# A change to a kernel

A Trainium2 kernel in raw Bass. Each change is traced through the code before it is run; then its result is given, and at the end why.

## The inputs

From the reference program:

~~~python
kernel_name = 'mk_flamingo_gated_d2_seqx_r8_b286d2'
~~~

The reference program's inputs, by name, type and shape:

~~~text
x: float32 [4, 256, 128]
ctx_512: float32 [4, 512, 64]
g_xattn: float32 [2]
g_ffn: float32 [2]
L0_xattn_Wk: float32 [128, 128]
L0_xattn_bk: float32 [128]
L0_xattn_Wq: float32 [128, 128]
L0_xattn_bq: float32 [128]
L0_xattn_Wv: float32 [128, 128]
L0_xattn_bv: float32 [128]
L0_xattn_Wck: float32 [64, 128]
L0_xattn_bck: float32 [128]
L0_xattn_Wcq: float32 [128, 128]
L0_xattn_bcq: float32 [128]
L0_xattn_Wcv: float32 [64, 128]
L0_xattn_bcv: float32 [128]
L0_xattn_Wp: float32 [128, 128]
L0_xattn_bp: float32 [128]
L0_ffn_gate_w: float32 [8, 128]
L0_ffn_wi_gate: float32 [8, 512, 128]
L0_ffn_wi_up: float32 [8, 512, 128]
L0_ffn_wo: float32 [8, 128, 512]
L1_xattn_Wq: float32 [128, 128]
L1_xattn_bq: float32 [128]
L1_xattn_Wk: float32 [64, 128]
L1_xattn_bk: float32 [128]
L1_xattn_Wv: float32 [64, 128]
L1_xattn_bv: float32 [128]
L1_ffn_Wg: float32 [8, 128]
L1_ffn_bg: float32 [8]
L1_ffn_w1: float32 [8, 256, 128]
L1_ffn_w2: float32 [8, 128, 128]
~~~

## The kernel

This version passes the check below. Parts that the changes do not touch are left out, as marked.

~~~python
from contextlib import ExitStack
import concourse.bass as bass
from concourse import mybir
F32 = mybir.dt.float32
BF16 = mybir.dt.bfloat16
U32 = mybir.dt.uint32
ALU = mybir.AluOpType
ACT = mybir.ActivationFunctionType
AX = mybir.AxisListType
P = 128
BANK = 512
EPS = 1e-5
CAPACITY_FACTOR = 1.25
NEG = -1.0e30
Q_PART = (0, 0, 0, 1, 1, 2)
K_PART = (0, 1, 2, 0, 1, 0)
B_Q, B_CQ, B_K = range(3)
def flamingo_gated_kernel(nc, a, out):
    B, S, D = a["x"].shape
    SC, DC = a["ctx_512"].shape[1:]
    H = 16
    HD = D // H
    SCALE = float(HD) ** -0.5
    NT = B * S // P
    QT = S // P
    NC = B * SC // P
    CT = SC // P
    TOK = B * S
    E = a["L0_ffn_gate_w"].shape[0]
    NF0 = a["L0_ffn_wi_gate"].shape[1] // P
    NF1 = a["L1_ffn_w1"].shape[1] // 2 // P
    CAPACITY = max(int(TOK / E * CAPACITY_FACTOR), 1)
    assert D == P and QT == 2 and CT == 4 and NF1 == 1 and NF0 == 4 and E == 8 and HD == 8
    PAIR, PAR = H // 2, 2
    ROWS = HD * len(Q_PART)
    ROWS_M = ROWS + 3
    QW = 2 * S
    KW = S + SC
    XW = QW + KW
    HA = HD + 1
    QUAD = 4
    NPT = 2 * 3 * QUAD
    RING = 3
    ctx = ExitStack()
    with ctx:
        def sb(name, shape, dt=F32):
            return ctx.enter_context(nc.sbuf_tensor(name, shape, dt))
        def sem(name):
            return ctx.enter_context(nc.semaphore(name))
# ... lines 50 to 53 left out
        w_v = sb("w_v", [P, D])
        w_p = sb("w_p", [P, D])
        w_ck = sb("w_ck", [DC + 1, D])
        w_cv = sb("w_cv", [DC + 1, D])
        w1_q = sb("w1_q", [P, D])
        w1_k = sb("w1_k", [DC + 1, D])
        w1_v = sb("w1_v", [DC + 1, D])
        w_perm = sb("w_perm", [P, 4, D])
        b_perm = sb("b_perm", [3, D])
        b_rows = sb("b_rows", [3, D])
        b1_row = sb("b1_row", [1, D])
        b_col = sb("b_col", [P, 3])
        b1_col = sb("b1_col", [P, 1])
        b_v = sb("b_v", [DC + 1, D])
        b_p = sb("b_p", [P, D])
        b_g = sb("b_g", [P, E])
        gates = sb("gates", [P, 4])
        tanh_g = sb("tanh_g", [P, 4])
        gw_rows = sb("gw_rows", [E, 2, D])
        gw_t = sb("gw_t", [P, 2, E])
        ident = sb("ident", [P, P])
# ... lines 75 to 85 left out
        h_t = sb("h_t", [P, TOK])
        c_t = sb("c_t", [DC + 1, NC * P])
        qk = sb("qk", [P, 2, XW])
        qk_r = sb("qk_r", [P, 2, XW])
        parts = sb("parts", [P, B, 3, XW], BF16)
        qcat = sb("qcat", [P, RING, PAR, PAIR, QW], BF16)
        kcat = sb("kcat", [P, RING, PAIR, KW], BF16)
        v_aug = sb("v_aug", [P, NT + NC, H, HA])
        N_P_PARTS = RING * 3 * XW // (2 * BANK)
        N_P_MORE = NPT - 2 * (2 * XW // BANK) - N_P_PARTS
        p_more = sb("p_more", [P, N_P_MORE * BANK])
        p_slots = [x.rearrange("p (s n) -> p s n", n=BANK)[:, i, :]
                   for x, m in ((qk[:, :, :].rearrange("p s n -> p (s n)"), 2 * XW // BANK),
                                (qk_r[:, :, :].rearrange("p s n -> p (s n)"), 2 * XW // BANK),
                                (parts[:, 0:RING].rearrange("p b c n -> p (b c n)")[:, 0:N_P_PARTS * 2 * BANK]
                                 .bitcast(F32), N_P_PARTS),
                                (p_more[:, :], N_P_MORE)) for i in range(m)]
# ... lines 103 to 106 left out
        nmax_t = sb("nmax_t", [2 * PAR * 3 * PAIR // 2, 2, S], BF16)
        o_sb = sb("o_sb", [P, 2, 2 * QT, QUAD, HA])
        o_rec = sb("o_rec", [P, 2, 2 * QT, QUAD])
        o_n = sb("o_n", [P, 2, 2 * QT, QUAD, HD])
        y_sb, y_t = h_sb, h_t
        x1_sb = sb("x1_sb", [P, NT, D])
        c_sb = x1_sb[:, :, :].rearrange("p t (u d) -> p (t u) d", d=DC)
        lg = sb("lg", [P, NT, E])
        top = sb("top", [P, NT, 8])
# ... lines 116 to 125 left out
        NRAW = 2
        def q_place(slot, first, n):
            return qcat[:, slot].rearrange("p a b n -> p (a b n)").bitcast(F32)[:, first:first + n]
        def k_place(slot, first, n):
            return kcat[:, slot].rearrange("p b n -> p (b n)").bitcast(F32)[:, first:first + n]
# ... lines 131 to 143 left out
        psum = ctx.enter_context(nc.psum_tensor("psum", [P, 8 * BANK], F32))
        def bank(i, n=1):
            return psum[:, i * BANK:(i + n) * BANK]
        in_x = sem("in_x")
        in_ctx = sem("in_ctx")
        in_w = sem("in_w")
        in_late = sem("in_late")
        consts = sem("consts")
        zero_in = [sem(f"zero_in{n}") for n in range(RING)]
        ones_in = [sem(f"ones_in{n}") for n in range(RING)]
        perm_in = sem("perm_in")
        tanh_in = sem("tanh_in")
        stats_in = [sem(f"stats_in{i}") for i in range(4)]
        rstd_in = [sem(f"rstd_in{i}") for i in range(4)]
        h_in = [sem(f"h_in{i}") for i in range(4)]
        job_done = sem("job_done")
        job_act = sem("job_act")
        job_dve = sem("job_dve")
        high_in = sem("high_in")
        rest_in = sem("rest_in")
        mid_in = sem("mid_in")
        parts_in = sem("parts_in")
        cat_in = [sem(f"cat_in{n}") for n in range(B)]
        cat_pool = sem("cat_pool")
        s1_full = sem("s1_full")
        s1_free = sem("s1_free")
        split_in = sem("split_in")
        mrow_in = [sem(f"mrow_in{n}") for n in range(2 * B)]
        s2_full = sem("s2_full")
        p_in = sem("p_in")
        masked = sem("masked")
        pv_done = sem("pv_done")
        ot_in = sem("ot_in")
        o_full = sem("o_full")
        o_clear = sem("o_clear")
        o_taken = sem("o_taken")
        rec_in = sem("rec_in")
        y_in = sem("y_in")
# ... lines 182 to 212 left out
        sc1_full = sem("sc1_full")
        nm1_in = sem("nm1_in")
        p1_in = sem("p1_in")
        p1t_full = sem("p1t_full")
        p1t_in = sem("p1t_in")
        o1_full = sem("o1_full")
        stored = sem("stored")
        dve_step = sem("dve_step")
        act_step = sem("act_step")
        pool_step = sem("pool_step")
        def linker(eng, s):
            count = [0]
            def link(ins):
                count[0] += 1
                ins.then_inc(s, 1)
                eng.wait_ge(s, count[0])
            return link
        jobs = [("ct", i, "act") for i in range(NC // 4)] + [("bias", 0, "act")]
        for b in range(B):
            jobs += [("xt", b // 2, "dve")] * (b % 2 == 0)
            jobs += [("q", b, "act"), ("k", b, "act"), ("ck", b, "act"), ("v", b, "act"), ("cv", b, "act")]
        def job_at(kind, index):
            return [j for j, (k, i, _) in enumerate(jobs) if (k, i) == (kind, index)][0]
        def taken_count(j):
            return sum(e == jobs[j][2] for _, _, e in jobs[:j + 1])
        def wait_taken(eng, j):
            eng.wait_ge(job_dve if jobs[j][2] == "dve" else job_act, taken_count(j))
        NPART = 2 * B
        PP = PAIR // 2
        def units_of(part):
            first = PP * (part % 2)
            u = [("cross", part, t, pair) for t in range(QT) for pair in range(first, first + PP)]
            u += [("late", part, 1, g) for g in range(first // 2, (first + PP) // 2)]
            return u + [("early", part, 0, first // 4)]
        TURN_LAG = 3
        N1 = len(units_of(0))
        pass1 = []
        for n in range(NPART):
            u = units_of(n)
            if n:
# ... lines 253 to 255 left out
        turn_at = {u[1]: i for i, u in enumerate(pass1) if u[0] == "turn"}
        split_after = {b: max(i for i, u in enumerate(pass1) if u[0] != "turn" and u[1] == b)
                       for b in range(NPART)}
        LEAD = N1 + 9
        def pass1_before(head):
            return min(len(pass1), LEAD + -(-head * (N1 + 1) // (H // 2)))
        NHEAD = B * H
        def q_cols(kind):
            return kind * S
        def k_cols(kind):
            return kind * S
        NHT = TOK // BANK
        TPH = BANK // P
        def expert_weights(layer, e):
            if layer == 0:
                return [a["L0_ffn_wi_gate"][e].rearrange("(n f) d -> f n d", f=P),
                        a["L0_ffn_wi_up"][e].rearrange("(n f) d -> f n d", f=P),
                        a["L0_ffn_wo"][e].rearrange("d (n f) -> d n f", f=P)]
            return [a["L1_ffn_w1"][e, 0:P, :].unsqueeze(1), a["L1_ffn_w1"][e, P:2 * P, :].unsqueeze(1),
                    a["L1_ffn_w2"][e].unsqueeze(1)]
        def nf_of(layer):
            return NF0 if layer == 0 else NF1
        def tr_jobs(layer):
            if layer == 0:
                return [[(m, n) for n in range(NF0)] for m in range(3)]
            return [[(m, 0) for m in range(3)]]
        block = ctx.enter_context(nc.Block())
        def experts_of(layer):
            nf = nf_of(layer)
            units = [(e, s, f) for e in range(E) for s in range(NHT) for f in range(nf)]
            lag = 2 if layer == 0 else 1
            down_after = {}
            trans_after = {}
            per = NHT * nf
            nj = len(tr_jobs(layer))
            for n in range(E * NHT):
                down_after.setdefault(min((n + 1) * nf - 1 + lag, len(units) - 1), []).append(n)
            for e in range(1, E):
                for j in range(nj):
                    at = (e - 1) * per + (3 + j if layer == 0 else 1)
                    trans_after.setdefault(at, []).append((e, j))
            return units, down_after, trans_after, nj
        O_BANK, OT_BANK = 6, 7
        TAKE_AT = 1
        N_CONSTS = 8
        COUNT_AFTER = 1
        KV1_BANK = [2, 3, 4, 5, 6, 7, 2, 3]
        N_IN_LATE = 11
        N_IN_W = 14
        ORDER = [experts_of(layer) for layer in range(2)]
        def lay_out(eng, b, groups, laid):
            for par, r in groups:
                half = slice(64 * par, 64 * par + 64)
                rows = slice(64 * par + HD * r, 64 * par + HD * (r + 1))
                eng.dma_start(qcat[rows, b % RING, par], parts[half, b, Q_PART[r], 0:QW]).then_inc(laid, 16)
                eng.dma_start(kcat[rows, b % RING], parts[half, b, K_PART[r], QW:XW]).then_inc(laid, 16)
            if b >= RING:
                for par in range(PAR):
                    other = slice(64 * (1 - par), 64 * (1 - par) + 3)
                    eng.dma_start(qcat[64 * par + ROWS:64 * par + ROWS_M, b % RING, par],
                                  qcat[other, b % RING, par]).then_inc(laid, 16)
        GROUPS = [(par, r) for par in range(PAR) for r in range(len(Q_PART))]
        SPLIT_DVE = 2
        N_POOL = 4
        def wait_laid(eng, b):
            if b == 0:
                eng.wait_ge(cat_pool, 32 * N_POOL)
            eng.wait_ge(cat_in[b], 32 * (len(GROUPS) - (N_POOL if b == 0 else 0)) + (16 * PAR if b >= RING else 0))
        @block.sync
        def _(sp):
            sp.dma_start(x_sb[:, :, :], a["x"].rearrange("b (t p) d -> p (b t) d", p=P)).then_inc(in_x, 16)
            sp.dma_start(c_sb[:, :, :], a["ctx_512"].rearrange("b (t p) d -> p (b t) d", p=P)).then_inc(in_ctx, 16)
            for b in range(RING):
                sp.wait_ge(parts_in, b + 1)
                sp.wait_ge(zero_in[b], 2)
                lay_out(sp, b, GROUPS[:len(GROUPS) - N_POOL] if b == 0 else GROUPS, cat_in[b])
            count = [0]
            def load(dst, src):
                sp.dma_start(dst, src).then_inc(in_late, 16)
                count[0] += 1
            load(w_p[:, :], a["L0_xattn_Wp"])
            load(b_p[:, :], a["L0_xattn_bp"].partition_broadcast(P))
            load(gw_rows[:, 0, :], a["L0_ffn_gate_w"])
            load(gw_rows[:, 1, :], a["L1_ffn_Wg"])
            load(b_g[:, :], a["L1_ffn_bg"].partition_broadcast(P))
            load(w1_q[:, :], a["L1_xattn_Wq"])
            load(b1_row[:, :], a["L1_xattn_bq"].unsqueeze(0))
            for w, n in ((w1_k, "k"), (w1_v, "v")):
                load(w[0:DC, :], a["L1_xattn_W" + n])
                load(w[DC:DC + 1, :], a["L1_xattn_b" + n].unsqueeze(0))
            assert count[0] == N_IN_LATE, count[0]
            for n in range(NPART):
                sp.wait_ge(s1_free, turn_at[n] + 1)
                for kind in range(2):
                    for par in range(PAR):
                        r = 3 * PP * (PAR * kind + par)
                        dst = qcat[64 * par + ROWS:64 * par + ROWS_M, n // 2 % RING, par]
                        sp.dma_start(dst[:, PP * (n % 2):PP * (n % 2 + 1), kind * S:kind * S + S],
                                     nmax_t[r:r + 3 * PP, n % 2, :]).then_inc(mrow_in[n], 16)
                if n == 2:
                    sp.wait_ge(s2_full, 3 * H)
                    sp.wait_ge(parts_in, B)
                    lay_out(sp, B - 1, GROUPS, cat_in[B - 1])
                if n == 4:
                    sp.wait_ge(s2_full, 3 * H * 2)
                    for e in range(NRAW):
                        for m, w in enumerate(expert_weights(0, e)):
                            sp.dma_start(raw[:, e, m, :, :], w).then_inc(raw_in[0][e], 16)
            for layer in range(2):
                nj = len(tr_jobs(layer))
                for e in range(NRAW if layer == 0 else 0, E):
                    if layer == 1 and e < NRAW:
                        sp.wait_ge(tr_full[0], len(tr_jobs(0)) * (E - NRAW + e + 1))
                    else:
                        sp.wait_ge(tr_full[layer], nj * (e - NRAW + 1))
                    for m, w in enumerate(expert_weights(layer, e)):
                        sp.dma_start(raw[:, e % NRAW, m, 0:nf_of(layer), :], w).then_inc(raw_in[layer][e % NRAW], 16)
            out_v = out.rearrange("b (t p) d -> p (b t) d", p=P)
            for s in range(NHT):
                sp.wait_ge(x4_in, s + 1)
                sp.dma_start(out_v[:, s * TPH:(s + 1) * TPH, :], x_sb[:, s * TPH:(s + 1) * TPH, :]).then_inc(stored, 16)
            sp.wait_ge(stored, 16 * NHT)
        @block.gpsimd
        def _(pool):
            link = linker(pool, pool_step)
            made = [0]
            def const(ins):
                made[0] += 1
                ins.then_inc(consts, 1)
                pool.wait_ge(consts, made[0])
# ... lines 386 to 389 left out
            const(pool.memset(half_neg[:, :], -0.5))
            const(pool.memset(c_t[DC:DC + 1, :], 1.0))
            const(pool.tensor_copy(ident_b[:, :], ident[:, :]))
            def lay_ones(slot):
                pool.wait_ge(zero_in[slot], 2)
                for par in range(PAR):
                    r = 64 * par + ROWS
                    pool.dma_start(kcat[r:r + 3, slot], ones_b[0:3 * PAIR, :]).then_inc(ones_in[slot], 16)
            pool.memset(kcat[:, 0], 0.0).then_inc(zero_in[0], 1)
            lay_ones(0)
            def rstd(i):
                pool.wait_ge(stats_in[i], NT)
                link(pool.tensor_scalar(ln_rstd[:, :], ln_mv[:, :, 1], EPS, None, ALU.add))
                pool.tensor_tensor(ln_rstd[:, :], ln_rstd[:, :], half_neg[:, :], ALU.pow).then_inc(rstd_in[i], 1)
            rstd(0)
            link(pool.memset(mask_b[:, :], 0.0))
            const(pool.affine_select(out=mask_b[:, :], in_=mask_b[:, :], pattern=[[-1, P]], compare_op=ALU.is_ge,
                                     fill=NEG, base=0, channel_multiplier=1))
            const(pool.affine_select(out=upto_b[:, :], in_=ones_b[:, 0:P], pattern=[[1, P]], compare_op=ALU.is_ge,
                                     fill=0.0, base=0, channel_multiplier=-1))
            const(pool.iota(iota_e[:, :], pattern=[[1, E]], base=0, channel_multiplier=0,
                            allow_small_or_imprecise_dtypes=True))
            const(pool.memset(v_aug[:, :, :, HD:HA], 1.0))
            pool.wait_ge(parts_in, 1)
            lay_out(pool, 0, GROUPS[len(GROUPS) - N_POOL:], cat_pool)
            pool.memset(qcat[:, 2], 0.0).then_inc(zero_in[2], 1)
            pool.memset(kcat[:, 2], 0.0).then_inc(zero_in[2], 1)
            for slot in range(1, RING):
                lay_ones(slot)
            for b in range(SPLIT_DVE, B):
                pool.wait_ge(high_in, b + 1)
                pool.wait_ge(rest_in, b)
                pool.wait_ge(parts_in, SPLIT_DVE)
                pool.tensor_tensor(qk_r[:, b % 2, :], qk[:, b % 2, :], parts[:, b, 0, :],
                                   ALU.subtract).then_inc(rest_in, 1)
            for b in range(SPLIT_DVE, B):
                pool.wait_ge(mid_in, b - SPLIT_DVE + 1)
                pool.tensor_tensor(parts[:, b, 2, :], qk_r[:, b % 2, :], parts[:, b, 1, :],
                                   ALU.subtract).then_inc(parts_in, 1)
            pool.wait_ge(in_late, 16 * N_IN_LATE)
            pool.wait_ge(tanh_in, 1)
            link(pool.tensor_scalar(bp_g[:, :], b_p[:, :], tanh_g[:, 0:1], None, ALU.mult))
            pool.tensor_tensor(x1_sb[:, :, :], x_sb[:, :, :], bp_g[:, :].unsqueeze(1).to_broadcast([P, NT, D]),
                               ALU.add).then_inc(xb_in, 1)
            def normalise(n):
                pool.wait_ge(rec_in, n + 1)
                link(pool.tensor_tensor(o_n[:, n % 2].rearrange("p k h d -> p (k h) d"),
                                        o_sb[:, n % 2].rearrange("p k h d -> p (k h) d")[:, :, 0:HD],
                                        o_rec[:, n % 2].rearrange("p k h -> p (k h)").unsqueeze(2)
                                        .to_broadcast([P, 2 * QT * QUAD, HD]), ALU.mult))
                b, at = n // (H // QUAD), n % (H // QUAD) * QUAD * HD
                pool.tensor_tensor(y_sb[:, QT * b:QT * (b + 1), at:at + QUAD * HD],
                                   o_n[:, n % 2, 0:QT].rearrange("p t h d -> p t (h d)"),
                                   o_n[:, n % 2, QT:2 * QT].rearrange("p t h d -> p t (h d)"),
                                   ALU.add).then_inc(y_in, 1)
            for head in range(NHEAD):
                pool.wait_ge(p_in, 3 * head + 1)
                diag = p_slots[(3 * head) % NPT].rearrange("p (c q) -> p c q", q=P)[:, 0:3:2, :]
                pool.affine_select(out=diag, in_=diag, pattern=[[0, 2], [1, P]], compare_op=ALU.is_ge, fill=0.0,
                                   base=0, channel_multiplier=-1).then_inc(masked, 1)
                if head % QUAD == QUAD - 1 and head >= 3 * QUAD:
                    normalise(head // QUAD - 3)
            normalise(NHEAD // QUAD - 3)
            normalise(NHEAD // QUAD - 2)
            normalise(NHEAD // QUAD - 1)
            for i in range(1, 4):
                rstd(i)
        @block.scalar
        def _(act):
            link = linker(act, act_step)
            count = [0]
            def load(dst, src):
                act.dma_start(dst, src).then_inc(in_w, 16)
                count[0] += 1
            load(w_ck[0:DC, :], a["L0_xattn_Wck"])
            load(w_ck[DC:DC + 1, :], a["L0_xattn_bck"].unsqueeze(0))
            load(w_cv[0:DC, :], a["L0_xattn_Wcv"])
            load(w_cv[DC:DC + 1, :], a["L0_xattn_bcv"].unsqueeze(0))
            load(w_q[:, :], a["L0_xattn_Wq"])
            load(w_cq[:, :], a["L0_xattn_Wcq"])
            load(w_k[:, :], a["L0_xattn_Wk"])
            for c, name in ((B_Q, "bq"), (B_CQ, "bcq"), (B_K, "bk")):
                load(b_rows[c:c + 1, :], a["L0_xattn_" + name].unsqueeze(0))
            load(w_v[:, :], a["L0_xattn_Wv"])
            load(b_v[DC:DC + 1, :], a["L0_xattn_bv"].unsqueeze(0))
            load(gates[:, 0:2], a["g_xattn"].partition_broadcast(P))
            load(gates[:, 2:4], a["g_ffn"].partition_broadcast(P))
            assert count[0] == N_IN_W, count[0]
            act.wait_ge(in_w, 16 * N_IN_W)
            act.activation(tanh_g[:, :], gates[:, :], ACT.Tanh).then_inc(tanh_in, 1)
            for j, (kind, i, engine) in enumerate(jobs):
                if engine != "act":
                    continue
                act.wait_ge(job_done, j + 1)
                if kind in ("q", "k", "ck") and i >= 2:
                    act.wait_ge(rest_in, i - 1)
                src, dst = bank(j % 8), qk[:, i % 2, :]
                if kind == "ct":
                    act.activation(c_t[0:DC, i * BANK:(i + 1) * BANK], src[0:DC, :], ACT.Copy).then_inc(job_act, 1)
                elif kind == "bias":
                    act.activation(b_col[:, :], src[:, 0:3], ACT.Copy).then_inc(job_act, 1)
                elif kind == "q":
                    act.wait_ge(job_act, taken_count(job_at("bias", 0)))
                    act.activation(dst[:, 0:S], src[:, 0:S], ACT.Identity, bias=b_col[:, B_Q:B_Q + 1])
                    act.activation(dst[:, S:QW], src[:, S:QW], ACT.Identity,
                                   bias=b_col[:, B_CQ:B_CQ + 1]).then_inc(job_act, 1)
                elif kind == "k":
                    act.activation(dst[:, QW:QW + S], src[:, 0:S], ACT.Identity,
                                   bias=b_col[:, B_K:B_K + 1]).then_inc(job_act, 1)
                elif kind == "v":
                    act.activation(v_aug[:, QT * i:QT * (i + 1), :, 0:HD],
                                   src[:, 0:QT * D].rearrange("p (t h d) -> p t h d", t=QT, h=H),
                                   ACT.Copy).then_inc(job_act, 1)
                elif kind == "cv":
                    act.activation(v_aug[:, NT + CT * i:NT + CT * (i + 1), :, 0:HD],
                                   src.rearrange("p (t h d) -> p t h d", t=CT, h=H), ACT.Copy).then_inc(job_act, 1)
                else:
                    act.activation(dst[:, QW + S:XW], src[:, :], ACT.Copy).then_inc(job_act, 1)
                    if i >= SPLIT_DVE:
                        act.wait_ge(job_act, taken_count(j))
                        act.activation(parts[:, i, 0, :], dst, ACT.Copy).then_inc(high_in, 1)
            for b in range(SPLIT_DVE, B):
                act.wait_ge(rest_in, b + 1)
                act.activation(parts[:, b, 1, :], qk_r[:, b % 2, :], ACT.Copy).then_inc(mid_in, 1)
            def take_values(n):
                act.wait_ge(pv_done, n + 1)
                if n >= 1:
                    act.wait_ge(o_full, n)
                act.activation(ot_sb[:, :], bank(O_BANK), ACT.Copy).then_inc(ot_in, 1)
            act.wait_ge(parts_in, B)
            for u in range(3 * NHEAD):
                head, w = u // 3, (S + P if u % 3 == 0 else BANK)
                if u == 2 * (2 * XW // BANK):
                    for n in range(RING):
                        wait_laid(act, n)
                act.wait_ge(s2_full, u + 1)
                if u >= NPT and u % (3 * QUAD) == 0:
                    act.wait_ge(pv_done, u // (3 * QUAD) - 1)
                act.activation(p_slots[u % NPT][:, 0:w], bank(4 + u % 2)[:, 0:w], ACT.Exp,
                               scale=SCALE).then_inc(p_in, 1)
                if u % (3 * QUAD) == TAKE_AT and u > 2 * 3 * QUAD:
                    take_values(u // (3 * QUAD) - 2)
            take_values(NHEAD // QUAD - 2)
            take_values(NHEAD // QUAD - 1)
            act.wait_ge(yt_full, 1)
            act.activation(y_t[:, 0:BANK], bank(0), ACT.Copy).then_inc(yt_act, 1)
            def take_ht(i):
                act.wait_ge(ht_full[i], 1)
                act.activation(h_t[:, 0:BANK], bank(0), ACT.Copy).then_inc(ht_act[i], 1)
            def experts(layer):
                units, _, trans_after, nj = ORDER[layer]
                take_ht(1 + 2 * layer)
                act.wait_ge(gap_in[layer], 1)
                act.activation(e_gap[:, :], gap[:, :], ACT.Exp).then_inc(e_gap_in[layer], 1)
                def take_weights(e, j):
                    k = nj * e + j
                    act.wait_ge(tr_full[layer], k + 1)
                    if e >= 2:
                        act.wait_ge(dn_full[layer], NHT * (e - 1))
                    w = tr_jobs(layer)[j]
                    if layer == 0:
                        dst = w_t[:, e % 2, w[0][0], :]
                        act.activation(dst, bank(k % 2), ACT.Copy).then_inc(wt_in[layer], 1)
                    else:
                        dst = w_t[:, e % 2, :, 0:P]
                        src = bank(k % 2)[:, 0:3 * P].rearrange("p (m f) -> p m f", m=3)
                        act.activation(dst, src, ACT.Copy).then_inc(wt_in[layer], 1)
                for j in range(nj):
                    take_weights(0, j)
# ... lines 559 to 566 left out
            for j in range(2 * B):
                act.wait_ge(kv1_full, j + 1)
                src = bank(KV1_BANK[j])
                if j < B:
                    act.activation(k1_t[:, j * BANK:(j + 1) * BANK], src, ACT.Copy).then_inc(kv1_act, 1)
                else:
                    dst = v1[:, CT * (j - B):CT * (j - B + 1), :]
                    act.activation(dst, src.rearrange("p (t d) -> p t d", t=CT), ACT.Copy).then_inc(kv1_act, 1)
            take_ht(2)
            for s in range(NHT):
# ... lines 577 to 587 left out
        def _(dve):
            link = linker(dve, dve_step)
            def permute_weights():
                dve.wait_ge(in_w, 16 * N_IN_W)
                for dst, src in ((w_perm[:, 0, :], w_q), (w_perm[:, 1, :], w_cq), (w_perm[:, 2, :], w_k),
                                 (w_perm[0:DC + 1, 3, :], w_ck), (b_perm[:, :], b_rows)):
                    dve.tensor_copy(dst.rearrange("k (par d pair) -> k par d pair", pair=PAIR, par=PAR),
                                    src[:, :].rearrange("k (pair par d) -> k par d pair", pair=PAIR, par=PAR))\
                       .then_inc(perm_in, 1)
# ... lines 597 to 610 left out
            def zero(slot):
                dve.memset(qcat[:, slot], 0.0).then_inc(zero_in[slot], 1)
                if slot:
                    dve.memset(kcat[:, slot], 0.0).then_inc(zero_in[slot], 1)
            zero(0)
            norm(0, x_sb, in_x, {0: 16})
            for j, (kind, i, engine) in enumerate(jobs):
                if kind == "xt":
                    dve.wait_ge(job_done, j + 1)
                    dve.tensor_copy(h_t[:, i * BANK:(i + 1) * BANK], bank(j % 8)).then_inc(job_dve, 1)
                elif kind == "cv" and i < SPLIT_DVE:
                    dve.wait_ge(job_act, taken_count(job_at("ck", i)))
                    dve.tensor_copy(parts[:, i, 0, :], qk[:, i, :]).then_inc(high_in, 1)
                    dve.wait_ge(high_in, i + 1)
                    dve.tensor_tensor(qk_r[:, i, :], qk[:, i, :], parts[:, i, 0, :],
                                      ALU.subtract).then_inc(rest_in, 1)
                    dve.wait_ge(rest_in, i + 1)
                    link(dve.tensor_copy(parts[:, i, 1, :], qk_r[:, i, :]))
                    dve.tensor_tensor(parts[:, i, 2, :], qk_r[:, i, :], parts[:, i, 1, :],
                                      ALU.subtract).then_inc(parts_in, 1)
            zero(1)
            def split_max(n):
                dve.wait_ge(s1_free, split_after[n] + 1)
                whole = nmax[:, n % 2].rearrange("p t k (r q) -> p t (k r) q", q=PP)
                part = [nmax_p[:, n % 2, :, :, i, :] for i in range(3)]
                link(dve.tensor_copy(part[0], whole))
                link(dve.tensor_tensor(nmax_r[:, :, :, :], whole, part[0], ALU.subtract))
                link(dve.tensor_copy(part[1], nmax_r[:, :, :, :]))
                dve.tensor_tensor(part[2], nmax_r[:, :, :, :], part[1], ALU.subtract).then_inc(split_in, 1)
            def take_sums(n):
                dve.wait_ge(o_full, n + 1)
                if n >= 2:
                    dve.wait_ge(y_in, n - 1)
                dve.tensor_copy(o_sb[:, n % 2], bank(OT_BANK).rearrange("p (k h c) -> p k h c", k=2 * QT, h=QUAD)
                                [:, :, :, 0:HA]).then_inc(o_taken, 1)
                dve.wait_ge(o_taken, n + 1)
                dve.reciprocal(o_rec[:, n % 2].rearrange("p k h -> p (k h)"),
                               o_sb[:, n % 2].rearrange("p k h d -> p (k h) d")[:, :, HD]).then_inc(rec_in, 1)
            dve.wait_ge(job_done, len(jobs))
            for j in range(len(jobs) - 8, len(jobs)):
                wait_taken(dve, j)
            dve.memset(bank(O_BANK), 0.0).then_inc(o_clear, 1)
            sums_after = {}
            for n in range(NHEAD // QUAD):
                at = min(pass1_before(QUAD * (n + 2) + 1) + 1, len(pass1) - 1)
                sums_after.setdefault(at, []).append(n)
            for i, u in enumerate(pass1):
# ... lines 658 to 687 left out
            def take_ht(i):
                dve.wait_ge(ht_full[i], 2)
                dve.tensor_copy(h_t[:, BANK:TOK], bank(1)).then_inc(ht_dve[i], 1)
            def choose(layer):
# ... lines 692 to 695 left out
                else:
                    link(dve.tensor_tensor(lg[:, :, :], src, b_g[:, :].unsqueeze(1).to_broadcast([P, NT, E]), ALU.add))
                for t in range(NT):
                    ins = dve.max(top[:, t, :], lg[:, t, :])
# ... lines 700 to 719 left out
            def combine(layer):
                if layer == 0:
                    dve.wait_ge(count_full, 1)
                    flat = "p k t e -> p (k t e)"
                    link(dve.tensor_scalar(fits[:, :, :, :].rearrange(flat), bank(7)[:, 0:2 * NT * E],
                                           float(CAPACITY) + 0.5, None, ALU.is_le))
                    link(dve.tensor_tensor(pick[:, :, :, :].rearrange(flat), pick[:, :, :, :].rearrange(flat),
                                           fits[:, :, :, :].rearrange(flat), ALU.mult))
                link(dve.tensor_tensor(comb[:, :, :], pick[:, 0, :, :], pick[:, 1, :, :], ALU.add))
            def experts(layer, x, x_out, x_out_in):
# ... lines 730 to 746 left out
                for i, (e, s, f) in enumerate(units):
                    n = NHT * e + s
                    dve.wait_ge(sg_in[layer], i + 1)
                    if f == 0 and n >= 2:
                        dve.wait_ge(dn_full[layer], n - 1)
                    dve.tensor_tensor(hh[:, n % 2, f, :], bank(3 + 2 * (i % 2)), sg[:, i % 2, :],
# ... lines 753 to 769 left out
            def max1(t):
                dve.wait_ge(sc1_full, t + 1)
                dve.tensor_reduce(s1_nmax[:, t:t + 1], bank(t % 2), AX.X, ALU.max, negate=True).then_inc(nm1_in, 1)
# ... lines 773 to 789 left out
        def _(pe):
            pe.wait_ge(consts, 4)
            for j, (kind, i, engine) in enumerate(jobs):
                if j >= 8:
                    wait_taken(pe, j - 8)
                dst = bank(j % 8)
                if kind == "xt":
                    for t in range(4 * i, 4 * i + 4):
                        pe.wait_ge(h_in[0], t + 1)
                        ins = pe.transpose(dst[:, (t % 4) * P:(t % 4 + 1) * P], h_sb[:, t, :], ident[:, :])
                elif kind == "ct":
                    pe.wait_ge(in_ctx, 16)
                    for t in range(4 * i, 4 * i + 4):
                        ins = pe.transpose(dst[0:DC, (t % 4) * P:(t % 4 + 1) * P], c_sb[:, t, :], ident[:, :])
                elif kind == "bias":
                    pe.wait_ge(in_w, 16 * N_IN_W)
                    pe.wait_ge(perm_in, 5)
                    ins = pe.transpose(dst[:, 0:3], b_perm[:, :], ident[0:3, 0:3])
                elif kind == "q":
                    if i % 2 == 0:
                        wait_taken(pe, job_at("xt", i // 2))
                    for c in range(2):
                        ins = pe.matmul(dst[:, c * S:(c + 1) * S], w_perm[:, c, :],
# ... lines 813 to 816 left out
                elif kind == "ck":
                    if i == 0:
                        for k in range(NC // 4):
                            wait_taken(pe, job_at("ct", k))
                    ins = pe.matmul(dst, w_perm[0:DC + 1, 3, :],
                                    c_t[:, i * SC:(i + 1) * SC], start=True, stop=True)
                elif kind == "v":
                    for t in range(QT):
                        tok = (QT * i + t) * P
                        pe.matmul(dst[:, t * P:(t + 1) * P], h_t[:, tok:tok + P], w_v[:, :],
                                  start=True, stop=False)
                        ins = pe.matmul(dst[:, t * P:(t + 1) * P], c_t[DC:DC + 1, 0:P], b_v[DC:DC + 1, :],
                                        start=False, stop=True)
                else:
# ... lines 831 to 834 left out
                ins.then_inc(job_done, 1)
            for j in range(len(jobs) - 8, len(jobs)):
                wait_taken(pe, j)
            def masked_scores(dst, q, k, width):
                pe.matmul(dst, q, k, start=True, stop=False, skip_group_check=True)
                return pe.matmul(dst[:, width - P:width], ident_b[:, :], mask_b[:, :], start=False, stop=True,
                                 skip_group_check=True)
            def pass1_unit(i):
# ... lines 843 to 855 left out
                b = part // 2
                if kind == "cross" and t == 0 and g == 0:
                    wait_laid(pe, b)
                    if b < RING:
                        pe.wait_ge(ones_in[b], 16 * PAR)
                for par in range(PAR):
                    q, k = qcat[:, b % RING, par], kcat[:, b % RING]
                    dst = bank(first + par)
                    if kind == "cross":
# ... lines 865 to 875 left out
            def scores2(head, part):
                b, h = head // H, head % H
                u = 3 * head + part
                if u >= 2:
                    pe.wait_ge(p_in, u - 1)
                if head % (H // 2) == 0 and part == 0:
                    pe.wait_ge(mrow_in[head // (H // 2)], 16 * 2 * PAR)
                dst, q, k = bank(4 + u % 2), qcat[:, b % RING, h % 2, h // 2, :], kcat[:, b % RING, h // 2, :]
                if part == 0:
                    pe.matmul(dst[:, 0:S], k[:, 0:P], q[:, 0:S], start=True, stop=True)
                    ins = pe.matmul(dst[:, S:S + P], k[:, P:S], q[:, P:S], start=True, stop=True)
                else:
                    for c in range(2):
                        key = S + (2 * (part - 1) + c) * P
                        ins = pe.matmul(dst[:, c * S:(c + 1) * S], k[:, key:key + P], q[:, S:QW],
                                        start=True, stop=True)
                ins.then_inc(s2_full, 1)
            def values(n, r):
                if r == 0:
                    if n >= 1:
                        pe.wait_ge(ot_in, n)
                    pe.wait_ge(masked, QUAD * (n + 1))
                if r == 2:
                    pe.wait_ge(p_in, 3 * QUAD * (n + 1))
                for j in range(QUAD):
                    head = QUAD * n + j
                    b, h = head // H, head % H
                    if r < 2:
                        p = p_slots[(3 * head) % NPT][:, (0 if r == 0 else S):(S if r == 0 else S + P)]
                        cols, v = slice(r * P, S), QT * b + r
                    else:
                        c = r - 2
                        p = p_slots[(3 * head + 1 + c // 2) % NPT][:, (c % 2) * S:(c % 2 + 1) * S]
                        cols, v = slice(S, 2 * S), NT + CT * b + c
                    ins = pe.matmul(bank(O_BANK)[32 * j:32 * j + HA, cols], v_aug[:, v, h, :], p,
                                    start=r in (0, 2), stop=r in (1, ROUNDS - 1), skip_group_check=True)
                if r == ROUNDS - 1:
                    ins.then_inc(pv_done, 1)
            def turn_values(n):
                pe.wait_ge(ot_in, n + 1)
                if n >= 1:
                    pe.wait_ge(o_taken, n)
                for k in range(2 * QT):
                    ins = pe.transpose(bank(OT_BANK)[:, k * P:(k + 1) * P], ot_sb[:, k * P:(k + 1) * P], ident[:, :])
                ins.then_inc(o_full, 1)
            ROUNDS = 2 + CT
            NG = NHEAD // QUAD
            pe.wait_ge(consts, N_CONSTS)
            pe.wait_ge(o_clear, 1)
            done = 0
            for u in range(3 * QUAD * (NG + 1)):
                n, k = u // (3 * QUAD), u % (3 * QUAD)
                if u % 3 == 0:
                    while done < pass1_before(u // 3):
                        pass1_unit(done)
                        done += 1
                if n < NG:
                    scores2(u // 3, u % 3)
                if n >= 2 and k == 3:
                    turn_values(n - 2)
                if n >= 1 and k % 2 == 1:
                    values(n - 1, k // 2)
            turn_values(NG - 1)
            pe.wait_ge(in_late, 16 * N_IN_LATE)
            pe.wait_ge(p_in, 3 * NHEAD)
            for layer in range(2):
                pe.transpose(bank(4)[:, layer * E:(layer + 1) * E], gw_rows[:, layer, :], ident[0:E, 0:E])
            pe.transpose(bank(4)[:, 2 * E:2 * E + 1], b1_row[:, :], ident[0:1, 0:1]).then_inc(gw_full, 1)
            pe.wait_ge(s1_free, len(pass1))
            for s in range(NHT):
                for t in range(TPH):
                    pe.wait_ge(y_in, H // QUAD * ((s * TPH + t) // QT + 1))
                    ins = pe.transpose(bank(s)[:, t * P:(t + 1) * P], y_sb[:, s * TPH + t, :], ident[:, :])
                ins.then_inc(yt_full, 1)
            for s in range(NHT):
                pe.wait_ge([yt_act, yt_dve][s], 1)
                for t in range(TPH):
                    tok = (s * TPH + t) * P
                    ins = pe.matmul(bank(2 + s)[:, t * P:(t + 1) * P], y_t[:, tok:tok + P], w_p[:, :],
                                    start=True, stop=True)
                ins.then_inc(proj_full, 1)
            def transpose_h(i):
                for s in range(NHT):
                    for t in range(TPH):
                        pe.wait_ge(h_in[i], s * TPH + t + 1)
                        ins = pe.transpose(bank(s)[:, t * P:(t + 1) * P], h_sb[:, s * TPH + t, :], ident[:, :])
                    ins.then_inc(ht_full[i], 1)
                pe.wait_ge(ht_act[i], 1)
                pe.wait_ge(ht_dve[i], 1)
            def experts(layer):
# ... lines 966 to 973 left out
                def transpose_weights(e, j):
                    k = nj * e + j
                    if j == 0:
                        pe.wait_ge(raw_in[layer][e % NRAW], 48 * (e // NRAW + 1))
                    if k >= 2:
                        pe.wait_ge(wt_in[layer], k - 1)
                    for c, (m, f) in enumerate(tr_jobs(layer)[j]):
                        ins = pe.transpose(bank(k % 2)[:, c * P:(c + 1) * P], raw[:, e % NRAW, m, f, :], ident[:, :])
                    ins.then_inc(tr_full[layer], 1)
                def go_down(n):
                    e, s = n // NHT, n % NHT
                    pe.wait_ge(wt_in[layer], nj * (e + 1))
                    pe.wait_ge(hh_in[layer], nf * (n + 1))
                    if n >= 2:
                        pe.wait_ge(dn_taken[layer], n - 1)
                    for t in range(TPH):
                        for f in range(nf):
                            ins = pe.matmul(bank(6 + n % 2)[:, t * P:(t + 1) * P], hh[:, n % 2, f, t * P:(t + 1) * P],
                                            w_t[:, e % 2, 2, f * P:(f + 1) * P], start=(f == 0), stop=(f == nf - 1))
                    ins.then_inc(dn_full[layer], 1)
                for j in range(nj):
                    transpose_weights(0, j)
                for i, (e, s, f) in enumerate(units):
                    if s == 0 and f == 0:
                        pe.wait_ge(wt_in[layer], nj * e + (2 if layer == 0 else 1))
                    if i >= 2:
# ... lines 1000 to 1003 left out
                    ins.then_inc(gu_full[layer], 1)
                    if i == COUNT_AFTER and layer == 0:
                        pe.wait_ge(pick_in, 1)
                        dst = bank(7)[:, 0:2 * NT * E].rearrange("p (k t e) -> p k t e", k=2, t=NT)
# ... lines 1008 to 1017 left out
            for j in range(2 * B):
# ... lines 1019 to 1025 left out
                if j < B:
                    ins = pe.matmul(dst, w1_k[:, :], c_t[:, j * SC:(j + 1) * SC], start=True, stop=True)
                else:
                    for c in range(CT):
                        tok = (CT * (j - B) + c) * P
                        ins = pe.matmul(dst[:, c * P:(c + 1) * P], c_t[:, tok:tok + P], w1_v[:, :],
                                        start=True, stop=True)
                ins.then_inc(kv1_full, 1)
            transpose_h(2)
            pe.wait_ge(kv1_act, 2 * B)
            for s in range(NHT):
                pe.matmul(bank(4 + s), w1_q[:, :], h_t[:, s * BANK:(s + 1) * BANK],
                          start=True, stop=True).then_inc(q1_full, 1)
            pe.wait_ge(q1_act, NHT)
            def scores1(t):
                if t >= 2:
                    pe.wait_ge(p1_in, t - 1)
                b = t // QT
                pe.matmul(bank(t % 2), q1_t[:, t * P:(t + 1) * P], k1_t[:, b * SC:(b + 1) * SC],
                          start=True, stop=True).then_inc(sc1_full, 1)
# ... lines 1046 to 1063 left out
_INS = ['x', 'ctx_512', 'g_xattn', 'g_ffn', 'L0_xattn_Wk', 'L0_xattn_bk', 'L0_xattn_Wq', 'L0_xattn_bq', 'L0_xattn_Wv',
        'L0_xattn_bv', 'L0_xattn_Wck', 'L0_xattn_bck', 'L0_xattn_Wcq', 'L0_xattn_bcq', 'L0_xattn_Wcv', 'L0_xattn_bcv',
        'L0_xattn_Wp', 'L0_xattn_bp', 'L0_ffn_gate_w', 'L0_ffn_wi_gate', 'L0_ffn_wi_up', 'L0_ffn_wo', 'L1_xattn_Wq',
        'L1_xattn_bq', 'L1_xattn_Wk', 'L1_xattn_bk', 'L1_xattn_Wv', 'L1_xattn_bv', 'L1_ffn_Wg', 'L1_ffn_bg',
        'L1_ffn_w1', 'L1_ffn_w2']
def kernel(**inputs):
# ... lines 1070 to 1075 left out
    for name in _INS:
        arr = _np.ascontiguousarray(inputs[name])
        arrays[f"in_{name}_dram"] = arr
        aps[name] = nc.dram_tensor(f"in_{name}_dram", arr.shape, _mybir.dt.from_np(arr.dtype),
                                   kind="ExternalInput").ap()
    out = nc.dram_tensor("out_0_dram", inputs["x"].shape, _mybir.dt.float32, kind="ExternalOutput").ap()
# ... lines 1082 to 1085 left out
~~~

## The check

Each version is built for the chip and then run in the instruction-level simulator with its race detector on. The run must end, and the outputs must be finite and agree with the reference within bounds. A version can fail by a data race, a semaphore race, a deadlock, NaN or inf, wrong values, a read of memory that it has not written, or a refusal by the build. The simulator fills memory that was never written with NaN and refuses most reads of bytes that still belong to an earlier tile.

## Change 1, to the kernel above

~~~diff
--- before.py
+++ after.py
@@ -160,6 +160,7 @@
         job_act = sem("job_act")
         job_dve = sem("job_dve")
         high_in = sem("high_in")
+        high_act = sem("high_act")
         rest_in = sem("rest_in")
         mid_in = sem("mid_in")
         parts_in = sem("parts_in")
@@ -228,9 +229,10 @@
                 eng.wait_ge(s, count[0])
             return link
         jobs = [("ct", i, "act") for i in range(NC // 4)] + [("bias", 0, "act")]
+        jobs += [("xt", 0, "dve")]
         for b in range(B):
-            jobs += [("xt", b // 2, "dve")] * (b % 2 == 0)
             jobs += [("q", b, "act"), ("k", b, "act"), ("ck", b, "act"), ("v", b, "act"), ("cv", b, "act")]
+            jobs += [("xt", 1, "dve")] * (b == 0)
         def job_at(kind, index):
             return [j for j, (k, i, _) in enumerate(jobs) if (k, i) == (kind, index)][0]
         def taken_count(j):
@@ -296,7 +298,7 @@
                     trans_after.setdefault(at, []).append((e, j))
             return units, down_after, trans_after, nj
         O_BANK, OT_BANK = 6, 7
-        TAKE_AT = 1
+        TAKE_AT = 0
         N_CONSTS = 8
         COUNT_AFTER = 1
         KV1_BANK = [2, 3, 4, 5, 6, 7, 2, 3]
@@ -325,7 +327,7 @@
         def _(sp):
             sp.dma_start(x_sb[:, :, :], a["x"].rearrange("b (t p) d -> p (b t) d", p=P)).then_inc(in_x, 16)
             sp.dma_start(c_sb[:, :, :], a["ctx_512"].rearrange("b (t p) d -> p (b t) d", p=P)).then_inc(in_ctx, 16)
-            for b in range(RING):
+            def lay_out_first(b):
                 sp.wait_ge(parts_in, b + 1)
                 sp.wait_ge(zero_in[b], 2)
                 lay_out(sp, b, GROUPS[:len(GROUPS) - N_POOL] if b == 0 else GROUPS, cat_in[b])
@@ -333,17 +335,20 @@
             def load(dst, src):
                 sp.dma_start(dst, src).then_inc(in_late, 16)
                 count[0] += 1
-            load(w_p[:, :], a["L0_xattn_Wp"])
-            load(b_p[:, :], a["L0_xattn_bp"].partition_broadcast(P))
-            load(gw_rows[:, 0, :], a["L0_ffn_gate_w"])
-            load(gw_rows[:, 1, :], a["L1_ffn_Wg"])
-            load(b_g[:, :], a["L1_ffn_bg"].partition_broadcast(P))
-            load(w1_q[:, :], a["L1_xattn_Wq"])
-            load(b1_row[:, :], a["L1_xattn_bq"].unsqueeze(0))
-            for w, n in ((w1_k, "k"), (w1_v, "v")):
-                load(w[0:DC, :], a["L1_xattn_W" + n])
-                load(w[DC:DC + 1, :], a["L1_xattn_b" + n].unsqueeze(0))
-            assert count[0] == N_IN_LATE, count[0]
+            def load_late():
+                load(w_p[:, :], a["L0_xattn_Wp"])
+                load(b_p[:, :], a["L0_xattn_bp"].partition_broadcast(P))
+                load(gw_rows[:, 0, :], a["L0_ffn_gate_w"])
+                load(gw_rows[:, 1, :], a["L1_ffn_Wg"])
+                load(b_g[:, :], a["L1_ffn_bg"].partition_broadcast(P))
+                load(w1_q[:, :], a["L1_xattn_Wq"])
+                load(b1_row[:, :], a["L1_xattn_bq"].unsqueeze(0))
+                for w, n in ((w1_k, "k"), (w1_v, "v")):
+                    load(w[0:DC, :], a["L1_xattn_W" + n])
+                    load(w[DC:DC + 1, :], a["L1_xattn_b" + n].unsqueeze(0))
+                assert count[0] == N_IN_LATE, count[0]
+            lay_out_first(0)
+            lay_out_first(1)
             for n in range(NPART):
                 sp.wait_ge(s1_free, turn_at[n] + 1)
                 for kind in range(2):
@@ -352,6 +357,9 @@
                         dst = qcat[64 * par + ROWS:64 * par + ROWS_M, n // 2 % RING, par]
                         sp.dma_start(dst[:, PP * (n % 2):PP * (n % 2 + 1), kind * S:kind * S + S],
                                      nmax_t[r:r + 3 * PP, n % 2, :]).then_inc(mrow_in[n], 16)
+                if n == 0:
+                    lay_out_first(2)
+                    load_late()
                 if n == 2:
                     sp.wait_ge(s2_full, 3 * H)
                     sp.wait_ge(parts_in, B)
@@ -417,7 +425,7 @@
             for slot in range(1, RING):
                 lay_ones(slot)
             for b in range(SPLIT_DVE, B):
-                pool.wait_ge(high_in, b + 1)
+                pool.wait_ge(high_act, b - SPLIT_DVE + 1)
                 pool.wait_ge(rest_in, b)
                 pool.wait_ge(parts_in, SPLIT_DVE)
                 pool.tensor_tensor(qk_r[:, b % 2, :], qk[:, b % 2, :], parts[:, b, 0, :],
@@ -507,7 +515,7 @@
                     act.activation(dst[:, QW + S:XW], src[:, :], ACT.Copy).then_inc(job_act, 1)
                     if i >= SPLIT_DVE:
                         act.wait_ge(job_act, taken_count(j))
-                        act.activation(parts[:, i, 0, :], dst, ACT.Copy).then_inc(high_in, 1)
+                        act.activation(parts[:, i, 0, :], dst, ACT.Copy).then_inc(high_act, 1)
             for b in range(SPLIT_DVE, B):
                 act.wait_ge(rest_in, b + 1)
                 act.activation(parts[:, b, 1, :], qk_r[:, b % 2, :], ACT.Copy).then_inc(mid_in, 1)
@@ -527,7 +535,7 @@
                     act.wait_ge(pv_done, u // (3 * QUAD) - 1)
                 act.activation(p_slots[u % NPT][:, 0:w], bank(4 + u % 2)[:, 0:w], ACT.Exp,
                                scale=SCALE).then_inc(p_in, 1)
-                if u % (3 * QUAD) == TAKE_AT and u > 2 * 3 * QUAD:
+                if u % (3 * QUAD) == TAKE_AT and u >= 2 * 3 * QUAD:
                     take_values(u // (3 * QUAD) - 2)
             take_values(NHEAD // QUAD - 2)
             take_values(NHEAD // QUAD - 1)
@@ -919,6 +927,7 @@
                     ins = pe.transpose(bank(OT_BANK)[:, k * P:(k + 1) * P], ot_sb[:, k * P:(k + 1) * P], ident[:, :])
                 ins.then_inc(o_full, 1)
             ROUNDS = 2 + CT
+            ROUND_AT = (2, 4, 6, 8, 10, 11)
             NG = NHEAD // QUAD
             pe.wait_ge(consts, N_CONSTS)
             pe.wait_ge(o_clear, 1)
@@ -933,8 +942,8 @@
                     scores2(u // 3, u % 3)
                 if n >= 2 and k == 3:
                     turn_values(n - 2)
-                if n >= 1 and k % 2 == 1:
-                    values(n - 1, k // 2)
+                if n >= 1 and k in ROUND_AT:
+                    values(n - 1, ROUND_AT.index(k))
             turn_values(NG - 1)
             pe.wait_ge(in_late, 16 * N_IN_LATE)
             pe.wait_ge(p_in, 3 * NHEAD)
~~~

### Trace

1. The hunks in order.
 - `high_act`: a new semaphore.
 - `jobs`: the second `xt` moves, which renumbers jobs and PSUM banks.
 - `TAKE_AT` goes from 1 to 0, and its guard from `>` to `>=`; this touches `ot_sb`, bank 6 and `ot_in`.
 - Sync queue: the lay-out of b=2 and the eleven late loads move to after the n=0 row DMAs (`cat_in[2]`, `in_late`, `mrow_in`).
 - Pool waits on `high_act`; ScalarE increments it.
 - `ROUND_AT`: the rounds of `values` move to k = 2, 4, 6, 8, 10, 11.

2. Sizes. S=256, SC=512, XW=1280. With the old rule `b // 2`, literal indices 0 and 1 fit B=4. KV1_BANK has 8 = 2B entries, so B=4, TOK=1024, NHT=2, NC=16, NHEAD=64, NG=16.

3. Job order. Old: ct 0-3, bias 4, xt0 5, b0 6-10, b1 11-15, xt1 16, b2 17-21, b3 22-26. New: xt1 11, b1 12-16, the rest unchanged. Does anything read `h_t[:, 512:]` too early? The q job with i=2 (17) runs `wait_taken(pe, job_at("xt", i // 2))`, which is `job_dve` >= 2. Jobs for b=1 read columns 256 to 511, from xt0. The q0 job waits for xt0 at `job_dve` >= 1.

4. Banks after renumbering. Job 11 writes bank 3 after taken(3), ct3. Job 19 reuses bank 3 after taken(11), `job_dve` >= 2. Job 13 reuses bank 5 after taken(5), `job_dve` >= 1. `taken_count` is computed from the list, so the engines agree. The last eight jobs, 19-26, are all ScalarE's.

5. Can VectorE block there? It runs xt0, then cv0 (needs ck0, job 8, taken), then xt1 (`job_done` >= 12), then cv1. Job 11 needs `h_in[0]` up to 8, which comes from the norm before this loop; the norm's body is partly left out, but its call is unchanged and precedes the loop. ScalarE's q2 needs `rest_in` >= 1, given at cv0. There is no cycle.

6. `high_act`. VectorE gives `high_in` 1 and 2 and waits for i+1, so only its own increments meet that wait. ScalarE gives `high_act` 1 for b=2 and 2 for b=3; Pool waits `b - SPLIT_DVE + 1` = 1, 2. Each increment sits on the write of `parts[:, i, 0, :]`, which itself follows `job_act` at `taken_count(j)`, so `qk` is complete too. `rest_in` goes 1, 2 from VectorE and 3, 4 from Pool behind `rest_in` >= b. ScalarE's overwrite of `qk[:, 0]` for i=2 still waits for `rest_in` >= 1. The split removes a possible mixed increment and creates none.

7. Does the sync queue stall by moving lay-out 2? It runs lay-outs 0 and 1 (`parts_in` 1 and 2, `zero_in` 2), then waits `s1_free >= turn_at[0] + 1`. N1 = 8+2+1 = 11 and LEAD = 20. The insertion lines of turns are left out; with TURN_LAG 3 and the N1+1 pace, turn 0 lies near index 14, inside b=0's second part. TensorE issues 20 units before head 0, and of the lay-outs and ones these need only b=0's.

8. ScalarE at u=10 (2*(2560//512)=10) runs `wait_laid(act, n)` for n up to 2, so it now depends on step 7. Lay-out 2 then needs `parts_in` >= 3, from Pool after ScalarE's mid copies, which come before the exp loop. It also needs `zero_in[2]` = 2 from Pool, given earlier. VectorE's first `take_sums` is at index 20+14+1 = 35, well past turn 0, so nothing holds `s1_free` back. The u=10 wait can be met.

9. Is `parts[:, 2]` overwritten before the moved DMAs read it? Slots 0-4 lie in `qk`, 5-9 in `qk_r`, 10-20 in `parts`. The first write of slot 10 is at u=10, after `cat_in[2]` reaches 384. DMA completion is what that full count means: the Trainium skill's DMA page says only the full increment shows that the data landed.

10. Lay-out 2's consumer: part 4 starts near 11+36 = 47 and is issued near head 19; it calls `wait_laid(pe, 2)`. Slot 2's ones rows have their own DMAs and `ones_in[2]`, in rows that `lay_out` does not write.

11. Does `mrow_in[1]` come late? It follows lay-out 2 and the loads on the queue, whose only waits were met in step 8. TensorE needs it at head 8; turn 1, near index 26, is issued by head 5 (20+8=28). VectorE's reuse of `nmax_t` is in left-out lines, but the waits of the sync queue stay independent of later turns.

12. Late loads. All eleven are issued and `count` ends at 11. Waits on `in_late`: Pool `pool.wait_ge(in_late, 16 * N_IN_LATE)`, TensorE the same after `turn_values(NG - 1)`. Could Pool's wait lock? Pool has by then given its `rest_in`, `parts_in`, zeros and ones. The sync queue needs TensorE, VectorE and ScalarE only up to turn 0, none of which needs `masked`. `values(0, 0)` at u=14 needs masked >= 4, and the loads are issued without it. The targets are separate tensors with no printed earlier writer.

13. `x1_sb` shares bytes with `c_sb`. Pool writes it after `high_act` >= 2, hence after ScalarE's takes of the ct jobs, hence after TensorE's reads.

14. Rounds of values. Group 1: r=0 at u=14, r=1 at 16, r=2 at 18, then 20, 22, 23. `ROUND_AT.index(k)` gives 0..5 and ROUNDS=6, so `pv_done` comes at u=23. r=0 waits masked >= 4; r=2 waits p_in >= 12. Each start/accumulate order within a quadrant is as before: 0,1 then 2..5. The start at r=2 clears bits for the first columns, but their sum is already finished.

15. `take_values` now. u=24 gives n=0: s2_full >= 25, then pv_done >= 1, issued at TensorE step 23. TensorE's scores at 25 and 26 need p_in 24 and 25; exp 24 gives the 25th before the take. Then values(1,0) at step 26 waits ot_in >= 1, and turn_values(0) at 27 waits the same. No step needs p_in 26 before `ot_in` 1. With TAKE_AT still 1, values at 26 would also have worked.

16. Middle, u=96: take_values(6) waits pv_done 7 (step 95) and o_full 6, from turn_values(5) at step 87. It overwrites `ot_sb` only after that transpose. Bank 6 is next written by values(7,0) at step 98, after ot_in >= 7. Bank 7 still waits `o_taken`.

17. Last: u=180 takes 13, and after the loop 14 and 15 follow. values(15,0) at step 194 waits ot_in >= 15, from take 14, which needs pv_done 15 (step 191) and o_full 14 (step 183). turn_values(14) at step 195 waits the same 15; values(15) ends at 203; turn_values(15) follows. All counts are hit once.

18. Reuse of P slots. At u=12n the wait is pv_done >= n-1, so values(n-2) has ended at step 12(n-1)+11 = 12n-1. The shifted rounds stay within the group, so slots of group n-2 are free. r=1 reads masked columns after the r=0 wait.

19. Weighing. Every changed wait is met by the intended increments, and no cycle appeared. The riskiest access is the P write into `parts` at u=10 against the later lay-out of b=2, closed by `wait_laid(act, n)`; its progress rests on turn 0 being within the first 20 units. The remaining doubt is in left-out turn and VectorE lines. The forecast is a pass.

Verdict before the run: it passes the check (chance of passing: 90 in 100).

### Result

The version passed the check.

## Why change 1 passed

A near version failed with a semaphore race:

~~~text
SemaphoreRace: Activation (I-609) increments semaphore 128:high_in from 2 to 3 and is not ordered after DVE (I-1512)'s wait for it >= 2, which can be met by DVE (I-1510) (incremented it to 2) and also by this update: on hardware the wait may pass after either.
~~~

From that version to this one:

~~~diff
--- before.py
+++ after.py
@@ -161,4 +161,5 @@
         job_dve = sem("job_dve")
         high_in = sem("high_in")
+        high_act = sem("high_act")
         rest_in = sem("rest_in")
         mid_in = sem("mid_in")
@@ -425,5 +426,5 @@
                 lay_ones(slot)
             for b in range(SPLIT_DVE, B):
-                pool.wait_ge(high_in, b + 1)
+                pool.wait_ge(high_act, b - SPLIT_DVE + 1)
                 pool.wait_ge(rest_in, b)
                 pool.wait_ge(parts_in, SPLIT_DVE)
@@ -515,5 +516,5 @@
                     if i >= SPLIT_DVE:
                         act.wait_ge(job_act, taken_count(j))
-                        act.activation(parts[:, i, 0, :], dst, ACT.Copy).then_inc(high_in, 1)
+                        act.activation(parts[:, i, 0, :], dst, ACT.Copy).then_inc(high_act, 1)
             for b in range(SPLIT_DVE, B):
                 act.wait_ge(rest_in, b + 1)
@@ -535,5 +536,5 @@
                 act.activation(p_slots[u % NPT][:, 0:w], bank(4 + u % 2)[:, 0:w], ACT.Exp,
                                scale=SCALE).then_inc(p_in, 1)
-                if u % (3 * QUAD) == TAKE_AT and u > 2 * 3 * QUAD:
+                if u % (3 * QUAD) == TAKE_AT and u >= 2 * 3 * QUAD:
                     take_values(u // (3 * QUAD) - 2)
             take_values(NHEAD // QUAD - 2)
~~~

The reported race is gone because each of the two `high` counters has one incrementing engine. The easiest place to break was VectorE's `dve.wait_ge(high_in, i + 1)` at i=1, which protects its read of `parts[:, 1, 0, :]` right after its own copy.

Before the change, xt1 stood after cv1. ScalarE's q for i=2 follows TensorE's wait for xt1, so its `high_in` increment for i=2 could only come after VectorE's wait for 2.

With xt1 right after b=0, VectorE takes it before cv1. ScalarE's i=2 work then needs only xt1 and `rest_in` >= 1, both available before cv1. In the near version its `parts[:, 2, 0, :]` copy still incremented `high_in`. The message says exactly this: an Activation update from 2 to 3, unordered after DVE's wait for >= 2, which either update can meet.

Here ScalarE gives `.then_inc(high_act, 1)`, and Pool waits `high_act, b - SPLIT_DVE + 1`, that is 1 and 2. The last differing line is a separate repair that the message does not report: with `TAKE_AT = 0`, the guard `u > 2 * 3 * QUAD` skips `take_values(0)` at u=24, and by the printed code TensorE would then wait at step 26 for an `ot_in` that ScalarE gives only at u=36. ScalarE's i=3 increment was never the problem, since q3 waits for `rest_in` >= 2.

The deciding rule, that a wait must not be met by different unordered increments, comes from the message. The Trainium skill's VectorE page adds that same-engine program order does not make the read after the write safe. No run on a chip is shown in which the wait passes early.

The trace in hindsight. Step 6 decided it: it saw that only VectorE's own increments now meet the `high_in` wait, and that ScalarE's 1 and 2 match Pool's. It called the shared counter only "a possible mixed increment"; it did not derive that moving xt1 ahead of cv1 removed the old order, though steps 3 and 5 hold the needed facts.

Recounted and right: N1 = 11, LEAD = 20, P slots 10 to 20 in `parts`, `cat_in[2]` = 384, round ends at 23, 95, 191 and 203.

Steps 7, 10 and 11 place turns by estimate, since the lines that insert them are left out; step 5 leans on a partly left-out norm, and step 11 on left-out VectorE lines. The result settles in the simulator that the early sync-queue wait ends and no race arises there.

To carry over. When a job moves earlier in a list shared by several engines, check every semaphore that two of them increment: the job's old place may have been the only thing ordering one engine's increment after the other's wait.
